# A change to a kernel

A Trainium2 kernel in raw Bass for eight cores. Each change is traced through the code before it is run; then its result is given, and at the end why.

## The inputs

From the reference program:

~~~python
kernel_name = 'mk_seq_preln_d1_jaxref_1024_02a35d'
def setup_inputs(seed: int = 0):
    np.random.seed(seed)
    _w = jnp.asarray
    def _L0_attn_setup():
        import jax, jax.numpy as jnp
        import numpy as np
        import math
        D_KEY = 64
        D_VALUE = 64
        NUM_HEADS = 16
        D_MODEL = D_VALUE * NUM_HEADS
        key = jax.random.key(seed)
        ks = jax.random.split(key, 5)
        B, N = (2, 2048)
        s = 1.0 / math.sqrt(D_MODEL)
        return {'x': jax.random.normal(ks[0], (B, N, D_MODEL), dtype=jnp.float32), 'Wq': jax.random.normal(ks[1], (D_MODEL, D_KEY * NUM_HEADS), dtype=jnp.float32) * s, 'Wk': jax.random.normal(ks[2], (D_MODEL, D_KEY * NUM_HEADS), dtype=jnp.float32) * s, 'Wv': jax.random.normal(ks[3], (D_MODEL, D_MODEL), dtype=jnp.float32) * s, 'Wp': jax.random.normal(ks[4], (D_MODEL, D_MODEL), dtype=jnp.float32) * s}
    _L0_attn_in = _L0_attn_setup()
    def _L0_ffn_setup():
        import jax, jax.numpy as jnp
        import numpy as np
        D_MODEL = 1024
        key = jax.random.key(seed)
        k_x, k_w, k_a1, k_a2 = jax.random.split(key, 4)
        x = jax.random.normal(k_x, (4, 2048, D_MODEL), dtype=jnp.float32)
        weight = jax.random.normal(k_w, (D_MODEL, D_MODEL), dtype=jnp.float32) * 0.02
        aux_weight1 = jax.random.normal(k_a1, (D_MODEL, D_MODEL), dtype=jnp.float32) * 0.02
        aux_weight2 = jax.random.normal(k_a2, (D_MODEL, D_MODEL), dtype=jnp.float32) * 0.02
        bias = jnp.zeros((D_MODEL,), dtype=jnp.float32)
        return {'x': x, 'weight': weight, 'aux_weight1': aux_weight1, 'aux_weight2': aux_weight2, 'bias': bias}
    _L0_ffn_in = _L0_ffn_setup()
    _d = {
        "L0_attn_x": _L0_attn_in["x"],
        "L0_attn_Wq": _L0_attn_in["Wq"],
        "L0_attn_Wk": _L0_attn_in["Wk"],
        "L0_attn_Wv": _L0_attn_in["Wv"],
        "L0_attn_Wp": _L0_attn_in["Wp"],
        "L0_ffn_weight": _L0_ffn_in["weight"],
        "L0_ffn_aux_weight1": _L0_ffn_in["aux_weight1"],
        "L0_ffn_aux_weight2": _L0_ffn_in["aux_weight2"],
        "L0_ffn_bias": _L0_ffn_in["bias"],
    }
    _x0 = _d["L0_attn_x"]
    _d["L0_attn_x"] = jax.random.normal(jax.random.fold_in(jax.random.key(seed), 1), (8, 2048, 1024), dtype=_x0.dtype)
    del _x0
    return _d
~~~

## The kernel

This version passes the check below.

~~~python
import contextlib
from collections import deque
import numpy as np
import ml_dtypes
import concourse.bass as bass
import concourse.mybir as mybir
from concourse.bass_utils import run_bass_kernel_spmd
F32 = mybir.dt.float32
BF16 = mybir.dt.bfloat16
AF = mybir.ActivationFunctionType
ALU = mybir.AluOpType
AX = mybir.AxisListType
N = 2048
D = 1024
NT = N // 128
NK = D // 128
NP = 8
EPS = 1e-5
VW = 96
PW = 66
TA = 4 * PW
GA = TA + 128
QC = 256
NSLOT = 3
BATCH = 2
NPB = 4
NXN = 4
NCQ = N // QC
MPI = 1024 // (2 * QC)
NU = NT // MPI
NQT = QC // 128
NPV = (NQT + 1) // 2
NFILL = 8 - 2 * NSLOT - NPV
class Sem:
    def __init__(self, handle, step):
        self.h = handle
        self.step = step
        self.n = 0
    def inc(self, instr):
        instr.then_inc(self.h, self.step)
        self.n += self.step
        return (self, self.n)
def build_program():
    nc = bass.Bass("TRN2", target_bir_lowering=False)
    x_d = nc.dram_tensor("x", [N, D], F32, kind="ExternalInput").ap()
    wqkv_d = nc.dram_tensor("wqkv", [3, NP, 128, NK * 128], F32, kind="ExternalInput").ap()
    big_d = {}
    for wn in ("w1t", "w2", "w3", "wp"):
        big_d[wn] = nc.dram_tensor(wn, [128, NK * D], F32, kind="ExternalInput").ap()
    bias_d = nc.dram_tensor("bias", [1, D], F32, kind="ExternalInput").ap()
    identb_d = nc.dram_tensor("identb", [128, 128], BF16, kind="ExternalInput").ap()
    identf_d = nc.dram_tensor("identf", [128, 128], F32, kind="ExternalInput").ap()
    out_d = nc.dram_tensor("out", [N, D], F32, kind="ExternalOutput").ap()
    ctx = contextlib.ExitStack()
    E = ctx.enter_context
    with ctx:
        def sb(name, cols, dt):
            return E(nc.sbuf_tensor(name, [128, cols], dt))
        S = sb("S", NK * N, BF16)
        aoT = sb("aoT", NP * N, BF16)
        qT = [sb(f"qT{i}", N, BF16) for i in range(2)]
        kT = [sb(f"kT{i}", N, BF16) for i in range(2)]
        v = [sb(f"v{i}", NT * 2 * VW, BF16) for i in range(2)]
        P = [sb(f"P{i}", 1024, BF16) for i in range(NPB)]
        wsl = [[sb(f"w{n}{i}", NK * 128, BF16) for i in range(2)] for n in "qkv"]
        bufA = sb("bufA", NK * D, BF16)
        bufB = sb("bufB", NK * D, BF16)
        bufC = sb("bufC", NK * D, BF16)
        xs = sb("xs", 6 * D, F32)
        xn = [sb(f"xn{i}", D, BF16) for i in range(NXN)]
        ao = [sb(f"ao{i}", QC, BF16) for i in range(2)]
        sq = [sb(f"sq{i}", N, BF16) for i in range(2)]
        identb = sb("identb_sb", 128, BF16)
        identf = sb("identf_sb", 128, F32)
        onesb = sb("onesb", 1, BF16)
        sixteenth = sb("sixteenth", 128, F32)
        biasb = sb("biasb", D, F32)
        mhalf = sb("mhalf", 1, F32)
        st6 = [sb(f"st6_{i}", 12, F32) for i in range(4)]
        mv = sb("mv", 2 * NT, F32)
        ve = sb("ve", NT, F32)
        rs = sb("rs", NT, F32)
        rs1 = sb("rs1", NT, F32)
        nm = sb("nm", NT, F32)
        ngm = sb("ngm", NT, F32)
        mv2 = sb("mv2", 2 * NT, F32)
        ve2 = sb("ve2", NT, F32)
        rs2 = sb("rs2", NT, F32)
        nm2 = sb("nm2", NT, F32)
        gm = sb("gm", 2, F32)
        g2 = sb("g2", 1, F32)
        cb = [sb(f"cb{i}", 1, F32) for i in range(2)]
        rc = [sb(f"rc{i}", 2 * NQT, F32) for i in range(2)]
        S_k = S[:].rearrange("p (k n) -> p k n", k=NK)
        ao_k = aoT[:].rearrange("p (k n) -> p k n", k=NP)
        A_k = bufA[:].rearrange("p (k n) -> p k n", k=NK)
        B_k = bufB[:].rearrange("p (k n) -> p k n", k=NK)
        A_h = bufA[:].rearrange("p (h k n) -> p h k n", h=2, k=NK)
        B_e = bufB[:].rearrange("p (e k n) -> p e k n", e=NK, k=NK)
        C_k = bufC[:].rearrange("p (k n) -> p k n", k=NK)
        wsl_k = [[w[:].rearrange("p (k n) -> p k n", k=NK) for w in ws] for ws in wsl]
        v_h = [t[:].rearrange("p (g c) -> p g c", c=VW) for t in v]
        aoT_f = aoT[:].bitcast(F32)
        bufC_f = bufC[:].bitcast(F32)
        x_tile = [aoT_f[:, D * t:D * (t + 1)] for t in range(8)]
        x_tile += [xs[:, D * t:D * (t + 1)] for t in range(6)]
        x_tile += [bufC_f[:, D * t:D * (t + 1)] for t in range(2)]
        S_f = S[:].bitcast(F32)
        xn2T = [S[:, 1024 * i:1024 * (i + 1)].rearrange("p (k n) -> p k n", k=NK) for i in range(3)]
        th = [S_f[:, 2048 + 1024 * i:2048 + 1024 * (i + 1)] for i in range(3)]
        sc = [E(nc.psum_tensor(f"sc{i}", [128, 1024], F32)) for i in range(NSLOT)]
        pv = [E(nc.psum_tensor(f"pv{i}", [128, 512], F32)) for i in range(NPV)]
        fl = [E(nc.psum_tensor(f"fl{i}", [128, 512], F32)) for i in range(NFILL)]
        bank = []
        for t in sc:
            bank += [t[:, 0:512], t[:, 512:1024]]
        PV0 = len(bank)
        bank += [t[:] for t in pv]
        FL0 = len(bank)
        bank += [t[:] for t in fl]
        bank_b = [b.bitcast(BF16) for b in bank]
        bank_free = [None] * 8
        TE, VE, SE, SP, GP = nc.tensor, nc.vector, nc.scalar, nc.sync, nc.gpsimd
        def esem(name):
            return Sem(E(nc.semaphore(name)), 1)
        def dsem(name):
            return Sem(E(nc.semaphore(name)), 16)
        s_te, s_ve, s_se, s_gp = esem("s_te"), esem("s_ve"), esem("s_se"), esem("s_gp")
        d_c = dsem("d_c")
        d_b = dsem("d_b")
        d_x = [dsem(f"d_x{t}") for t in range(NT)]
        d_w = [[dsem(f"d_w{n}{i}") for i in range(2)] for n in "qkv"]
        d_A = [dsem(f"d_A{i}") for i in range(4)]
        d_B = [dsem(f"d_B{i}") for i in range(4)]
        d_C = [dsem(f"d_C{i}") for i in range(4)]
        d_o = [dsem(f"d_o{i}") for i in range(3)]
        waited = {}
        def need(eng, *tokens):
            for tok in tokens:
                if tok is None:
                    continue
                sem, n = tok
                if waited.get((eng, sem), 0) < n:
                    eng.wait_ge(sem.h, n)
                    waited[(eng, sem)] = n
        for t in range(NT):
            x_rows = x_d[128 * t:128 * (t + 1), :]
            d_x[t].inc(SP.dma_start(x_tile[t], x_rows))
        x_in = [(d_x[t], 16) for t in range(NT)]
        d_c.inc(SE.dma_start(identb[:], identb_d))
        const_in = d_c.inc(SE.dma_start(identf[:], identf_d))
        def load_slice(n, p):
            return d_w[n][p % 2].inc(GP.dma_start(wsl[n][p % 2][:], wqkv_d[n, p]))
        w_in = {}
        half_in = s_gp.inc(GP.memset(mhalf[:], -0.5))
        need(SE, half_in)
        s_se.inc(SE.activation(nm2[:, 0:1], mhalf[:, 0:1], AF.Identity))
        GP.memset(sixteenth[:], -1.0 / 16.0)
        GP.memset(onesb[:], 1.0)
        for i in range(2):
            gp_ones = s_gp.inc(GP.memset(v[i][:], 1.0))
        def load_quarter(dst, sems, wn, i, after):
            need(GP, *after)
            return sems[i].inc(GP.dma_start(dst[:, 2048 * i:2048 * (i + 1)], big_d[wn][:, 2048 * i:2048 * (i + 1)]))
        quarters = deque()
        ring = {"banks": list(range(8)), "i": 0}
        def next_bank():
            b = ring["banks"][ring["i"] % len(ring["banks"])]
            ring["i"] += 1
            need(TE, bank_free[b])
            return b
        S_in = [[] for _ in range(4)]
        k_in, q_in, v_in = {}, {}, {}
        proj_mm = {}
        sq_in = {}
        g_mm = {}
        def proj_mms(n, p, g, b):
            need(TE, w_in[(n, p)], *S_in[g])
            for k in range(NK):
                ins = TE.matmul(bank[b], wsl_k[n][p % 2][:, k, :], S_k[:, k, 512 * g:512 * (g + 1)],
                                start=(k == 0), stop=(k == NK - 1))
                if k < NK - 1:
                    yield 1
            proj_mm[(n, p)] = s_te.inc(ins)
        def evict_qk(n, p, g, b, eng, sem):
            dst = (qT, kT)[n][p % 2][:, 512 * g:512 * (g + 1)]
            need(eng, proj_mm[(n, p)], qk_done.get(p - 2))
            (q_in, k_in)[n][(p, g)] = bank_free[b] = sem.inc(
                SE.copy(dst, bank[b]) if eng is SE else VE.tensor_copy(dst, bank[b]))
        def square(n, p, g):
            src = (qT, kT)[n][p % 2][:, 512 * g:512 * (g + 1)]
            need(VE, (q_in, k_in)[n][(p, g)], g_mm.get((n, p - 1)))
            sq_in[(n, p, g)] = s_ve.inc(VE.tensor_mul(sq[n][:, 512 * g:512 * (g + 1)], src, src))
        soon = []
        def unit_k(p, g):
            b = next_bank()
            yield from proj_mms(1, p, g, b)
            evict_qk(1, p, g, b, VE, s_ve)
            soon.append(lambda: square(1, p, g))
        def unit_q(p, g):
            b = next_bank()
            yield from proj_mms(0, p, g, b)
            evict_qk(0, p, g, b, VE, s_ve)
            soon.append(lambda: square(0, p, g))
        def v_mms(p, g, b):
            need(TE, w_in[(2, p)], *S_in[g])
            for j in range(4):
                t = 4 * g + j
                for k in range(NK):
                    ins = TE.matmul(bank[b][:, 128 * j:128 * (j + 1)], S_k[:, k, 128 * t:128 * (t + 1)],
                                    wsl_k[2][p % 2][:, k, :], start=(k == 0), stop=(k == NK - 1),
                                    skip_group_check=True)
                    if (j, k) != (3, NK - 1):
                        yield 0.25
            proj_mm[(2, p)] = s_te.inc(ins)
        def evict_v(p, g, b, eng, sem):
            dst = v_h[p % 2][:, 8 * g:8 * (g + 1), 0:64]
            src = bank[b].rearrange("p (g c) -> p g c", c=64)
            need(eng, proj_mm[(2, p)], pv_done.get(p - 2), gp_ones)
            v_in[(p, g)] = bank_free[b] = sem.inc(
                SE.copy(dst, src) if eng is SE else VE.tensor_copy(dst, src))
        def unit_v(p, g):
            b = next_bank()
            yield from v_mms(p, g, b)
            evict_v(p, g, b, VE, s_ve)
        def run(unit):
            for _ in unit:
                pass
        g_in = {}
        cb_in = {}
        def guard1(p, b, own):
            for n in range(2):
                need(TE, gp_ones, bank_free[b], *[sq_in[(n, p, g)] for g in range(4)])
                for t in range(NT):
                    ins = TE.matmul(bank[b][:, GA + NT * n + t:GA + NT * n + t + 1],
                                    sq[n][:, 128 * t:128 * (t + 1)],
                                    onesb[:], start=own, stop=True, skip_group_check=True)
                g_mm[(n, p)] = s_te.inc(ins)
            def evict():
                need(VE, g_mm[(1, p)], g_in.get("gm_read"))
                g_in["gm"] = bank_free[b] = s_ve.inc(VE.tensor_reduce(
                    gm[:], bank[b][:, GA:GA + 2 * NT].rearrange("p (n t) -> p n t", n=2), AX.X, ALU.max))
            return evict
        def guard2(p, b, own):
            need(TE, g_in["gm"], const_in, bank_free[b])
            mm = g_in["gm_read"] = s_te.inc(TE.matmul(bank[b][0:2, TA:TA + 128], gm[:], identf[:],
                                                      start=own, stop=True, skip_group_check=True))
            def evict():
                need(VE, mm, g_in.get("g2_read"))
                m = g_in["g2"] = s_ve.inc(VE.reduce_max(g2[0:2, :], bank[b][0:2, TA:TA + 128], axis=AX.X))
                if not own:
                    need(VE, m)
                    m = s_ve.inc(VE.memset(bank[b][:, TA:TA + 128], 0.0))
                bank_free[b] = m
            return evict
        def guard3(p, b, own):
            need(TE, g_in["g2"], gp_ones, bank_free[b])
            mm = g_in["g2_read"] = s_te.inc(TE.matmul(bank[b][:, GA:GA + 1], sixteenth[0:2, :], g2[0:2, :],
                                                      start=own, stop=True, skip_group_check=True))
            def evict():
                need(VE, mm, exp_done.get(p - 2))
                cb_in[p] = bank_free[b] = s_ve.inc(VE.tensor_copy(cb[p % 2][:], bank[b][:, GA:GA + 1]))
            return evict
        fold = {"w12": [], "w123": {}}
        def unit_w12(e, ch):
            b = next_bank()
            assert A_in[(ch, 3)] and B_in[e | 1]
            for k in range(NK):
                need(TE, A_in[(ch, k // 2)], B_in[e | 1])
                ins = TE.matmul(bank[b], B_e[:, e, k, :], A_h[:, ch, k, :], start=(k == 0), stop=(k == NK - 1))
                if k < NK - 1:
                    yield 1
            fold["w12_mm"] = s_te.inc(ins)
            need(VE, fold["w12_mm"])
            fold["w12_in"] = bank_free[b] = s_ve.inc(
                VE.tensor_copy(C_k[:, e, 512 * ch:512 * (ch + 1)], bank[b]))
            if (e, ch) == (0, 0):
                for i in range(4):
                    quarters.append(lambda t, i=i: load_half_quarter(1, i, [fold["w12_mm"], t]))
            if (e, ch) == (NK - 1, 1):
                fold["w3_in"] = []
                for i in range(4):
                    quarters.append(lambda t, i=i: fold["w3_in"].append(
                        load_quarter(bufA, d_A, "w3", i, [fold["w12_mm"], t])))
        def unit_w123(ct, fh):
            b = next_bank()
            need(TE, fold["w12_in"])
            for k in range(NK):
                need(TE, fold["w3_in"][k // 2])
                ins = TE.matmul(bank[b], C_k[:, k, 128 * ct:128 * (ct + 1)],
                                A_k[:, k, 512 * fh:512 * (fh + 1)], start=(k == 0), stop=(k == NK - 1))
                if k < NK - 1:
                    yield 1
            fold["w123_mm"] = s_te.inc(ins)
            need(VE, fold["w123_mm"], fold["w12_mm"])
            fold["w123_in"] = bank_free[b] = s_ve.inc(
                VE.tensor_copy(B_k[:, ct, 512 * fh:512 * (fh + 1)], bank[b]))
            if (ct, fh) == (NK - 1, 1):
                fold["wp_in"] = []
                for i in range(4):
                    quarters.append(lambda t, i=i: fold["wp_in"].append(
                        load_quarter(bufC, d_C, "wp", i, [fold["w123_mm"], t])))
        qk_mm, exp_in, pv_mm = {}, {}, {}
        qk_done, exp_done, pv_done = {}, {}, {}
        norm_in, ao_mm, aoT_in = {}, {}, {}
        iters = [(p, c, u) for p in range(NP) for c in range(NCQ) for u in range(NU)]
        def emit_qk(t):
            p, c, u = iters[t]
            s = t % NSLOT
            need(TE, bank_free[2 * s], bank_free[2 * s + 1])
            need(TE, q_in[(p, (QC * c) // 512)])
            for i in range(MPI):
                m = MPI * u + i
                need(TE, k_in[(p, m // 4)])
                for h in range(2):
                    ins = TE.matmul(sc[s][:, 512 * h + QC * i:512 * h + QC * (i + 1)],
                                    kT[p % 2][64 * h:64 * (h + 1), 128 * m:128 * (m + 1)],
                                    qT[p % 2][64 * h:64 * (h + 1), QC * c:QC * (c + 1)],
                                    start=True, stop=True, tile_position=(64 * h, 0),
                                    skip_group_check=True)
            qk_mm[t] = s_te.inc(ins)
            qk_done[p] = qk_mm[t]
        def emit_exp(t):
            p, c, u = iters[t]
            s = t % NSLOT
            need(SE, qk_mm[t], cb_in[p], pv_mm.get(t - NPB))
            exp_in[t] = s_se.inc(SE.activation(P[t % NPB][:], sc[s][:], AF.Exp,
                                               bias=cb[p % 2][:], scale=0.125))
            bank_free[2 * s] = bank_free[2 * s + 1] = exp_done[p] = exp_in[t]
        def emit_pv(t):
            p, c, u = iters[t]
            need(TE, exp_in[t], bank_free[PV0])
            for i in range(MPI):
                m = MPI * u + i
                need(TE, v_in[(p, m // 4)])
                for qt in range(NQT):
                    for h in range(2):
                        col = PW * (qt * 2 + h)
                        off = 512 * h + QC * i + 128 * qt
                        ins = TE.matmul(bank[PV0][:, col:col + 65],
                                        P[t % NPB][:, off:off + 128],
                                        v[p % 2][:, VW * (2 * m + h):VW * (2 * m + h) + 65],
                                        start=(u == 0 and i == 0 and qt == 0 and h == 0),
                                        stop=(u == NU - 1 and i == MPI - 1), skip_group_check=True)
            pv_mm[t] = s_te.inc(ins)
            pv_done[p] = pv_mm[t]
        def emit_norm(p, c):
            i = (p * NCQ + c) % 2
            nb = 2 * NQT
            need(VE, pv_done[p], norm_in.get((p * NCQ + c) - 2))
            sums = bank[PV0][:, 0:PW * nb].rearrange("p (g c) -> p g c", c=PW)
            m = s_ve.inc(VE.reciprocal(rc[i][:], sums[:, :, 64]))
            need(VE, m, ao_mm.get((p * NCQ + c) - 2))
            norm_in[p * NCQ + c] = bank_free[PV0] = s_ve.inc(VE.tensor_tensor(
                ao[i][:].rearrange("p (g c) -> p g c", c=64), sums[:, :, 0:64],
                rc[i][:].unsqueeze(2).to_broadcast([128, nb, 64]), ALU.mult))
        def turn_half(p, c, qt):
            i = (p * NCQ + c) % 2
            area = bank[PV0][:, TA:TA + 128]
            need(TE, norm_in[p * NCQ + c], const_in, bank_free[PV0])
            mm = ao_mm[p * NCQ + c] = s_te.inc(TE.matmul(area, ao[i][:, 128 * qt:128 * (qt + 1)], identb[:],
                                                         start=False, stop=True, skip_group_check=True))
            need(VE, mm)
            m = aoT_in[(p, c)] = s_ve.inc(VE.tensor_copy(
                ao_k[:, p, QC * c + 128 * qt:QC * c + 128 * (qt + 1)], area))
            if qt < NQT - 1:
                need(VE, m)
                m = s_ve.inc(VE.memset(area, 0.0))
            bank_free[PV0] = m
        def turn_last(p, c, b):
            i = (p * NCQ + c) % 2
            need(TE, norm_in[p * NCQ + c], const_in)
            for qt in range(NQT):
                ins = TE.transpose(bank_b[b][:, 128 * qt:128 * (qt + 1)],
                                   ao[i][:, 128 * qt:128 * (qt + 1)], identb[:])
            mm = ao_mm[p * NCQ + c] = s_te.inc(ins)
            need(VE, mm)
            aoT_in[(p, c)] = bank_free[b] = s_ve.inc(
                VE.tensor_copy(ao_k[:, p, QC * c:QC * (c + 1)], bank_b[b][:, 0:QC]))
        xr = {}
        x1_in, add_done, x2_in, xn2_in, t2_mm, xn2T_in, ff_mm, tanh_in, th_in, out_in = ({} for _ in range(10))
        xn_read = {}
        wp_add = {}
        stage = {"tail": False}
        late = []
        norm_later = []
        def scalar_soon(thunk):
            if stage["tail"]:
                thunk()
            else:
                late.append(thunk)
        def reload(t):
            need(SP, add_done.get(t - 6), xn_in[8 + t % 6])
            xr[t] = d_x[t].inc(SP.dma_start(xs[:, D * (t % 6):D * (t % 6 + 1)], x_d[128 * t:128 * (t + 1), :]))
        def x1_tile(t):
            return xs[:, D * (t % 6):D * (t % 6 + 1)]
        def emit_base(t):
            need(GP, xr[t], rs1_in)
            x1_in[t] = s_gp.inc(GP.tensor_scalar(x1_tile(t), x1_tile(t), rs1[:, t:t + 1], nm[:, t:t + 1],
                                                 ALU.mult, ALU.add))
        early = {}
        def wp_mms(t, fh, b, ks):
            for k in ks:
                ins = TE.matmul(bank[b], ao_k[:, k, 128 * t:128 * (t + 1)],
                                C_k[:, k, 512 * fh:512 * (fh + 1)], start=(k == ks[0]), stop=(k == ks[-1]))
                if k != ks[-1]:
                    yield 1
            mm = s_te.inc(ins)
            need(VE, mm, x1_in[t], early.get((t, fh)))
            xh = x1_tile(t)[:, 512 * fh:512 * (fh + 1)]
            wp_add[(t, fh)] = bank_free[b] = s_ve.inc(VE.tensor_add(xh, xh, bank[b]))
        def unit_wp_early(t, fh):
            b = next_bank()
            need(TE, *fold["wp_in"], aoT_in[(NP - 2, (128 * t) // QC)])
            yield from wp_mms(t, fh, b, range(NP - 1))
            early[(t, fh)] = wp_add[(t, fh)]
        def unit_wp(t, fh):
            b = next_bank()
            need(TE, *fold["wp_in"], aoT_in[(NP - 1, (128 * t) // QC)])
            yield from wp_mms(t, fh, b, range(NP - 1, NP) if (t, fh) in early else range(NP))
            if stage["tail"]:
                x1_stats(t, fh)
            else:
                soon.append(lambda: x1_stats(t, fh))
        def x1_stats(t, fh):
            need(VE, wp_add[(t, fh)])
            st = st6[t % 4]
            m = s_ve.inc(VE.bn_stats(st[:, 6 * fh:6 * (fh + 1)], x1_tile(t)[:, 512 * fh:512 * (fh + 1)]))
            if fh == 1:
                need(VE, m)
                m = s_ve.inc(VE.bn_aggr(mv2[:, 2 * t:2 * t + 2], st[:]))
                need(VE, m)
                m = s_ve.inc(VE.tensor_scalar(ve2[:, t:t + 1], mv2[:, 2 * t + 1:2 * t + 2], EPS, None, ALU.add))
                need(GP, m, gp_ones)
                m = s_gp.inc(GP.tensor_tensor(rs2[:, t:t + 1], ve2[:, t:t + 1], mhalf[:, 0:1], ALU.pow))
                need(GP, m)
                m = s_gp.inc(GP.tensor_scalar(nm2[:, t:t + 1], mv2[:, 2 * t:2 * t + 1], rs2[:, t:t + 1],
                                              -1.0, ALU.mult, ALU.mult))
                def normalise():
                    if stage["tail"]:
                        need(SE, m, xn_read.get(t - NXN), wp_add[(t, 1)])
                        xn2_in[t] = s_se.inc(SE.activation(xn[t % NXN][:], x1_tile(t), AF.Identity,
                                                           bias=nm2[:, t:t + 1], scale=rs2[:, t:t + 1]))
                    else:
                        need(GP, m, xn_read.get(t - NXN), wp_add[(t, 1)])
                        xn2_in[t] = s_gp.inc(GP.tensor_scalar(xn[t % NXN][:], x1_tile(t), rs2[:, t:t + 1],
                                                              nm2[:, t:t + 1], ALU.mult, ALU.add))
                if stage["tail"]:
                    norm_later.append(normalise)
                else:
                    normalise()
        def unit_t2(t):
            b = next_bank()
            need(TE, xn2_in[t])
            for k in range(NK):
                ins = TE.transpose(bank_b[b][:, 128 * k:128 * (k + 1)], xn[t % NXN][:, 128 * k:128 * (k + 1)],
                                   identb[:])
                if k < NK - 1:
                    yield 0.25
            xn_read[t] = s_te.inc(ins)
            eng, sem = (SE, s_se) if stage["tail"] else (VE, s_ve)
            need(eng, xn_read[t], ff_mm.get(t - 3), proj_mm[(0, NP - 1)], proj_mm[(1, NP - 1)],
                 proj_mm[(2, NP - 1)])
            dst, src = S[:, 1024 * (t % 3):1024 * (t % 3 + 1)], bank_b[b][:, 0:1024]
            xn2T_in[t] = bank_free[b] = sem.inc(SE.copy(dst, src) if stage["tail"] else VE.tensor_copy(dst, src))
        def last_tile():
            t = NT - 1
            sums = []
            def add_and_store(h, c0, w, m):
                need(VE, m)
                m = s_ve.inc(VE.tensor_add(h, h, x1_tile(t)[:, c0:c0 + w]))
                need(SP, m)
                d_o[t % 3].inc(SP.dma_start(out_d[128 * t:128 * (t + 1), c0:c0 + w], h))
            for c0, w in ((0, 512), (512, 256), (768, 256)):
                b = next_bank()
                need(TE, fold["w123_in"], xn2T_in[t])
                for k in range(NK):
                    ins = TE.matmul(bank[b][:, 0:w], xn2T[t % 3][:, k, :], B_k[:, k, c0:c0 + w],
                                    start=(k == 0), stop=(k == NK - 1))
                ff_mm[t] = s_te.inc(ins)
                need(VE, ff_mm[t], out_in.get(t - 3), bias_in)
                h = th[t % 3][:, c0:c0 + w]
                m = bank_free[b] = s_ve.inc(VE.tensor_add(h, bank[b][:, 0:w], biasb[:, c0:c0 + w]))
                need(SE, m)
                m = s_se.inc(SE.activation(h, h, AF.Tanh))
                sums.append((h, c0, w, m))
                if c0 == 768:
                    for args in sums:
                        add_and_store(*args)
            return
            yield
        def unit_ff(t, fh):
            b = next_bank()
            need(TE, fold["w123_in"], xn2T_in[t])
            for k in range(NK):
                ins = TE.matmul(bank[b], xn2T[t % 3][:, k, :], B_k[:, k, 512 * fh:512 * (fh + 1)],
                                start=(k == 0), stop=(k == NK - 1))
                if k < NK - 1:
                    yield 1
            ff_mm[t] = s_te.inc(ins)
            need(VE, ff_mm[t], out_in.get(t - 3), bias_in)
            h = th[t % 3][:, 512 * fh:512 * (fh + 1)]
            m0 = bank_free[b] = s_ve.inc(VE.tensor_add(h, bank[b], biasb[:, 512 * fh:512 * (fh + 1)]))
            def rest():
                need(SE, m0)
                m = s_se.inc(SE.activation(h, h, AF.Tanh))
                need(GP, m, wp_add[(t, fh)])
                add_done[t] = s_gp.inc(GP.tensor_add(h, h, x1_tile(t)[:, 512 * fh:512 * (fh + 1)]))
                if fh == 1:
                    need(SP, add_done[t])
                    out_in[t] = d_o[t % 3].inc(SP.dma_start(out_d[128 * t:128 * (t + 1), :], th[t % 3]))
                    if t + 6 < NT:
                        reload(t + 6)
            scalar_soon(rest)
        t1_mm = {}
        xn_in = {}
        xn1 = [xn[i] if i < NXN else P[i - NXN] for i in range(2 * NXN)]
        def ln1_tile(t):
            need(VE, x_in[t])
            st = st6[t % 4]
            for h in range(2):
                m = s_ve.inc(VE.bn_stats(st[:, 6 * h:6 * (h + 1)], x_tile[t][:, 512 * h:512 * (h + 1)]))
            need(VE, m)
            m = s_ve.inc(VE.bn_aggr(mv[:, 2 * t:2 * t + 2], st[:]))
            need(VE, m)
            s_ve.inc(VE.tensor_scalar(ngm[:, t:t + 1], mv[:, 2 * t:2 * t + 1], -1.0, None, ALU.mult))
            m = s_ve.inc(VE.tensor_scalar(ve[:, t:t + 1], mv[:, 2 * t + 1:2 * t + 2], EPS, None, ALU.add))
            need(GP, m, gp_ones)
            m = s_gp.inc(GP.tensor_tensor(rs[:, t:t + 1], ve[:, t:t + 1], mhalf[:, 0:1], ALU.pow))
            if t % 4 == 0:
                need(GP, m)
                nm_in[t] = s_gp.inc(GP.tensor_tensor(nm[:, t:t + 1], ngm[:, t:t + 1], rs[:, t:t + 1], ALU.mult))
                return
            eng, sem = (VE, s_ve) if t == NT - 1 else (GP, s_gp)
            need(eng, m, t1_mm.get(t - 2 * NXN))
            xn_in[t] = sem.inc(eng.tensor_scalar(xn1[t % (2 * NXN)][:], x_tile[t], ngm[:, t:t + 1],
                                                 rs[:, t:t + 1], ALU.add, ALU.mult))
        nm_in = {}
        def ln1_se(t):
            need(SE, nm_in[t], t1_mm.get(t - 2 * NXN))
            xn_in[t] = s_se.inc(SE.activation(xn1[t % (2 * NXN)][:], x_tile[t], AF.Identity,
                                              bias=nm[:, t:t + 1], scale=rs[:, t:t + 1]))
        def ln1_turn(t, eng, sem):
            b = next_bank()
            need(TE, xn_in[t], const_in)
            for k in range(NK):
                ins = TE.transpose(bank_b[b][:, 128 * k:128 * (k + 1)],
                                   xn1[t % (2 * NXN)][:, 128 * k:128 * (k + 1)], identb[:])
            t1_mm[t] = s_te.inc(ins)
            need(eng, t1_mm[t])
            dst = S_k[:, :, 128 * t:128 * (t + 1)]
            src = bank_b[b][:, 0:1024].rearrange("p (k n) -> p k n", k=NK)
            bank_free[b] = sem.inc(SE.copy(dst, src) if eng is SE else VE.tensor_copy(dst, src))
            S_in[t // 4].append(bank_free[b])
        def first_proj(n, p, g):
            b = next_bank()
            run(v_mms(p, g, b) if n == 2 else proj_mms(n, p, g, b))
            return b
        need(TE, const_in)
        for _ in range(20):
            TE.matmul(bank[7][:, 0:128], identb[:], identb[:], start=True, stop=True)
        need(GP, x_in[0])
        w_in[(1, 0)] = load_slice(1, 0)
        for t in range(4):
            ln1_tile(t)
            if t == 0:
                ln1_se(0)
            if t == 1:
                w_in[(0, 0)] = load_slice(0, 0)
            ln1_turn(t, SE, s_se)
            for _ in range((8, 12, 14, 8)[t]):
                TE.matmul(bank[7][:, 0:128], identb[:], identb[:], start=True, stop=True)
        w_in[(2, 0)] = load_slice(2, 0)
        for g in range(NT // 4 - 1):
            t0 = 4 * g + 4
            ln1_tile(t0)
            ln1_tile(t0 + 1)
            ln1_se(t0)
            bk = first_proj(1, 0, g)
            bq = first_proj(0, 0, g)
            evict_qk(1, 0, g, bk, SE, s_se)
            ln1_turn(t0, SE, s_se)
            evict_qk(0, 0, g, bq, SE, s_se)
            ln1_turn(t0 + 1, SE, s_se)
            ln1_tile(t0 + 2)
            ln1_tile(t0 + 3)
            if g == 0:
                w_in[(1, 1)] = load_slice(1, 1)
                ln1_turn(6, SE, s_se)
                ln1_turn(7, SE, s_se)
                evict_v(0, 0, first_proj(2, 0, 0), SE, s_se)
            elif g == 1:
                bv = first_proj(2, 0, 1)
                ln1_turn(10, SE, s_se)
                evict_v(0, 1, bv, SE, s_se)
                ln1_turn(11, SE, s_se)
                evict_qk(1, 1, 0, first_proj(1, 1, 0), SE, s_se)
            else:
                for h in range(3):
                    square(1, 0, h)
                    square(0, 0, h)
                ln1_turn(14, SE, s_se)
                bv = first_proj(2, 0, 2)
                ln1_turn(15, VE, s_ve)
                evict_v(0, 2, bv, SE, s_se)
                evict_qk(1, 1, 1, first_proj(1, 1, 1), SE, s_se)
        b = first_proj(1, 0, 3)
        evict_qk(1, 0, 3, b, VE, s_ve)
        square(1, 0, 3)
        b = first_proj(0, 0, 3)
        evict_qk(0, 0, 3, b, SE, s_se)
        square(0, 0, 3)
        evict_qk(1, 1, 2, first_proj(1, 1, 2), SE, s_se)
        ring["banks"] = [7, 4, 5, 6]
        ring["i"] = 0
        b = next_bank()
        values = v_mms(0, 3, b)
        for _ in range(8):
            next(values)
        guard1(0, next_bank(), True)()
        for t in range(BATCH):
            emit_qk(t)
        guard2(0, next_bank(), True)()
        for _ in range(8):
            next(values)
        guard3(0, next_bank(), True)()
        run(values)
        evict_v(0, 3, b, VE, s_ve)
        for g in range(3):
            square(1, 1, g)
        need(GP, x_in[NT - 1])
        for n in (0, 2):
            w_in[(n, 1)] = load_slice(n, 1)
        A_in, B_in = {}, {}
        def load_half_quarter(ch, i, after):
            need(GP, *after)
            c0 = 4096 * ch + 1024 * i
            A_in[(ch, i)] = d_A[i].inc(GP.dma_start(bufA[:, c0:c0 + 1024], big_d["w1t"][:, c0:c0 + 1024]))
        def load_columns(e, after):
            need(GP, *after)
            B_in[e] = d_B[e // 2].inc(GP.dma_start(bufB[:, 1024 * e:1024 * (e + 1)],
                                                   big_d["w2"][:, 1024 * e:1024 * (e + 1)]))
        for i in range(4):
            quarters.append(lambda t, i=i: load_half_quarter(0, i, [t]))
        for e in range(NK):
            quarters.append(lambda t, e=e: load_columns(e, [t]))
        need(VE, xn_in[NT - 4], xn_in[NT - 2])
        s_ve.inc(VE.tensor_mul(nm[:], ngm[:], rs[:]))
        rs1_in = s_ve.inc(VE.tensor_scalar(rs1[:], rs[:], 1.0, None, ALU.add))
        ring["banks"] = [FL0]
        units = deque()
        cur = []
        def advance(cost):
            while not cur and units:
                unit = units.popleft()
                c = next(unit, None)
                if c is not None:
                    cur.append(unit)
                    cost -= c
            while cur and cost > 0:
                c = next(cur[0], None)
                if c is None:
                    cur.pop()
                else:
                    cost -= c
        def finish():
            if cur:
                run(cur.pop())
        folds = deque()
        for j in range(16):
            folds.append(lambda j=j: unit_w12(j % NK, j // NK))
        for j in range(16):
            folds.append(lambda j=j: unit_w123(j // 2, j % 2))
        N_FOLD = [8, 4, 4, 4, 4, 4, 4]
        def queue_pair(p):
            if p > 0:
                units.append(unit_v(p, 3))
            if p + 1 == NP:
                for t, fh in ((4, 1), (5, 0), (5, 1)):
                    units.append(unit_wp_early(t, fh))
                return
            mine = [folds.popleft() for _ in range(N_FOLD[p])]
            keys = [lambda g=g: unit_k(p + 1, g) for g in range(3 if p == 0 else 0, 4)]
            queries = [lambda g=g: unit_q(p + 1, g) for g in range(4)]
            values = [lambda g=g: unit_v(p + 1, g) for g in range(3)]
            for make in mine + keys + queries + values if p == NP - 2 else keys + queries + values + mine:
                units.append(make())
        LAG = 3
        def end_step(t):
            while norm_later:
                norm_later.pop(0)()
            if 6 <= t + 2 < NT:
                scalar_soon(lambda: emit_base(t + 2))
            return
            yield
        def push_tail(t):
            units.append(unit_wp(t, 0))
            if t >= LAG:
                units.append(unit_ff(t - LAG, 0))
            units.append(unit_wp(t, 1))
            if t >= LAG:
                units.append(unit_ff(t - LAG, 1))
            if t >= 1:
                units.append(unit_t2(t - 1))
            units.append(end_step(t))
        def push_chunk(c):
            for t in range((QC * c) // 128, (QC * (c + 1)) // 128):
                push_tail(t)
        guards = {(5, 0): guard1, (6, 0): guard2, (7, 0): guard3}
        late_guards = {(6, 2): guard1, (7, 0): guard2, (7, 2): guard3}
        n_iter = len(iters)
        PERP = NCQ * NU
        for t0 in range(0, n_iter, BATCH):
            p, c, u = iters[t0]
            step = u // BATCH
            if t0 % PERP == 0:
                queue_pair(p)
                if p == NP - 2:
                    need(SP, pv_mm[t0 - 1])
                    for t in range(6):
                        reload(t)
                        emit_base(t)
            if (p, c, step) == (1, 3, 0):
                bias_in = d_b.inc(GP.dma_start(biasb[:], bias_d.partition_broadcast(128)))
            if (step == 0 and c in ((5, 6, 7) if p == 0 else (1, 2, 3))) and p + 2 < NP:
                n = (1, 0, 2)[(c - 1) % 4]
                need(GP, proj_mm[(n, p)], pv_mm.get(t0 - 1))
                w_in[(n, p + 2)] = load_slice(n, p + 2)
            if quarters and (step == 1 or (p == 0 and step == 3)):
                quarters.popleft()(pv_mm.get(t0 - 1))
            for t in range(t0, t0 + BATCH):
                emit_exp(t)
            while late:
                late.pop(0)()
            for t in range(t0 + BATCH, min(t0 + 2 * BATCH, n_iter)):
                emit_qk(t)
            if cur and step % 2:
                finish()
            else:
                advance(4)
            for t in range(t0, t0 + BATCH):
                emit_pv(t)
            prev = (p, c - 1) if c else (p - 1, NCQ - 1)
            guard = (late_guards if p == NP - 2 else guards).get((c, step))
            evict = guard(p + 1, PV0, False) if guard and p + 1 < NP else None
            if step in (1, 2) and prev[0] >= 0:
                turn_half(*prev, step - 1)
                if step == 2 and p == NP - 1 and c:
                    push_chunk(c - 1)
            if evict:
                evict()
            if step == NU // BATCH - 1:
                emit_norm(p, c)
            while soon:
                soon.pop(0)()
        finish()
        while soon:
            soon.pop(0)()
        while late:
            late.pop(0)()
        stage["tail"] = True
        ring["banks"] = list(range(8))
        ring["i"] = 0
        for _ in range(2):
            run(units.popleft())
        turn_last(NP - 1, NCQ - 1, next_bank())
        push_chunk(NCQ - 1)
        for t, fh in ((NT - 3, 0), (NT - 3, 1), (NT - 2, 0)):
            units.append(unit_ff(t, fh))
        units.append(unit_t2(NT - 1))
        units.append(unit_ff(NT - 2, 1))
        units.append(last_tile())
        while units:
            run(units.popleft())
        for s in d_o:
            SP.wait_ge(s.h, s.n)
        nc.all_engine_barrier()
    return nc
_NC_CACHE = {}
def _get_nc():
    if "nc" not in _NC_CACHE:
        _NC_CACHE["nc"] = build_program()
    return _NC_CACHE["nc"]
def _rows(w):
    w = np.asarray(w, dtype=np.float32)
    return np.ascontiguousarray(w.reshape(NK, 128, -1).transpose(1, 0, 2).reshape(128, -1))
def _columns(w, parts):
    w = np.asarray(w, dtype=np.float32)
    return np.ascontiguousarray(w.reshape(NK, 128, parts, -1).transpose(1, 2, 0, 3).reshape(128, -1))
def _slices(w):
    w = np.asarray(w, dtype=np.float32)
    return w.reshape(NK, 128, NP, 128).transpose(2, 1, 0, 3).reshape(NP, 128, NK * 128)
def kernel(L0_attn_x, L0_attn_Wq, L0_attn_Wk, L0_attn_Wv, L0_attn_Wp,
           L0_ffn_weight, L0_ffn_aux_weight1, L0_ffn_aux_weight2, L0_ffn_bias):
    x = np.ascontiguousarray(np.asarray(L0_attn_x, dtype=np.float32))
    shared = {
        "wqkv": np.ascontiguousarray(np.stack([_slices(L0_attn_Wq), _slices(L0_attn_Wk), _slices(L0_attn_Wv)])),
        "wp": _rows(L0_attn_Wp),
        "w1t": _columns(np.asarray(L0_ffn_weight, dtype=np.float32).T, 2),
        "w2": _columns(L0_ffn_aux_weight1, NK),
        "w3": _rows(L0_ffn_aux_weight2),
        "bias": np.ascontiguousarray(np.asarray(L0_ffn_bias, dtype=np.float32).reshape(1, D)),
        "identb": np.eye(128, dtype=ml_dtypes.bfloat16),
        "identf": np.eye(128, dtype=np.float32),
    }
    nc = _get_nc()
    in_maps = [{"x": np.ascontiguousarray(x[b]), **shared} for b in range(8)]
    res = run_bass_kernel_spmd(nc, in_maps, core_ids=list(range(8)))
    return np.stack([r["out"] for r in res.results], axis=0)
~~~

## The check

Each version is built for the chip and then run in the instruction-level simulator with its race detector on. The run must end, and the outputs must be finite and agree with the reference within bounds. A version can fail by a data race, a semaphore race, a deadlock, NaN or inf, wrong values, a read of memory that it has not written, or a refusal by the build. The simulator fills memory that was never written with NaN and refuses most reads of bytes that still belong to an earlier tile.

## Change 1, to the kernel above

~~~diff
--- before.py
+++ after.py
@@ -398,6 +398,7 @@
             need(GP, xr[t], rs1_in)
             x1_in[t] = s_gp.inc(GP.tensor_scalar(x1_tile(t), x1_tile(t), rs1[:, t:t + 1], nm[:, t:t + 1],
                                                  ALU.mult, ALU.add))
+        xn2T_half = {}
         early = {}
         def wp_mms(t, fh, b, ks):
             for k in ks:
@@ -462,19 +463,26 @@
             need(eng, xn_read[t], ff_mm.get(t - 3), proj_mm[(0, NP - 1)], proj_mm[(1, NP - 1)],
                  proj_mm[(2, NP - 1)])
             dst, src = S[:, 1024 * (t % 3):1024 * (t % 3 + 1)], bank_b[b][:, 0:1024]
+            if t == NT - 1:
+                xn2T_in[t] = s_se.inc(SE.copy(dst[:, 0:512], src[:, 0:512]))
+                xn2T_half[t] = bank_free[b] = s_se.inc(SE.copy(dst[:, 512:1024], src[:, 512:1024]))
+                return
             xn2T_in[t] = bank_free[b] = sem.inc(SE.copy(dst, src) if stage["tail"] else VE.tensor_copy(dst, src))
         def last_tile():
             t = NT - 1
             sums = []
             def add_and_store(h, c0, w, m):
-                need(VE, m)
-                m = s_ve.inc(VE.tensor_add(h, h, x1_tile(t)[:, c0:c0 + w]))
+                eng, sem = (GP, s_gp) if w == 512 else (VE, s_ve)
+                need(eng, m)
+                m = sem.inc(eng.tensor_add(h, h, x1_tile(t)[:, c0:c0 + w]))
                 need(SP, m)
                 d_o[t % 3].inc(SP.dma_start(out_d[128 * t:128 * (t + 1), c0:c0 + w], h))
             for c0, w in ((0, 512), (512, 256), (768, 256)):
                 b = next_bank()
                 need(TE, fold["w123_in"], xn2T_in[t])
                 for k in range(NK):
+                    if k == NK // 2:
+                        need(TE, xn2T_half[t])
                     ins = TE.matmul(bank[b][:, 0:w], xn2T[t % 3][:, k, :], B_k[:, k, c0:c0 + w],
                                     start=(k == 0), stop=(k == NK - 1))
                 ff_mm[t] = s_te.inc(ins)
@@ -587,8 +595,9 @@
             if g == 0:
                 w_in[(1, 1)] = load_slice(1, 1)
                 ln1_turn(6, SE, s_se)
+                bv = first_proj(2, 0, 0)
                 ln1_turn(7, SE, s_se)
-                evict_v(0, 0, first_proj(2, 0, 0), SE, s_se)
+                evict_v(0, 0, bv, SE, s_se)
             elif g == 1:
                 bv = first_proj(2, 0, 1)
                 ln1_turn(10, SE, s_se)
~~~

### Trace

1. The hunks in order.
 - Hunk 1 adds an empty dict, `xn2T_half`, in the build scope.
 - Hunk 2a, in `unit_t2`, splits the PSUM-to-S copy for t = 15 into two ScalarE copies of 512 bf16 columns. `xn2T_in[15]` is the first and `xn2T_half[15]`, also `bank_free[b]`, the second.
 - Hunk 2b, in `add_and_store`, moves the w = 512 residual add from VectorE to GpSimd. It touches `th[0][:, 0:512]`, `xs`, s_gp and d_o[0].
 - Hunk 2c, in `last_tile`, adds a TensorE wait at k = 4 on `xn2T_half[15]`.
 - Hunk 3 at g = 0 issues `first_proj(2, 0, 0)` before `ln1_turn(7, ...)`, with its eviction still after that turn. It touches two PSUM banks of the ring.

2. Hunk 2a: are engine and semaphore right? The new branch hardcodes SE and s_se. `unit_t2(NT - 1)` is appended after `stage["tail"] = True`, and `(SE, s_se) if stage["tail"]` gives the same engine. Hence `need(eng, xn_read[t], ff_mm.get(t - 3), ...)` puts its waits on the queue that runs both copies. The name `xn2T_half` is bound while the program is being built, before the closures run, and the early `return` merely ends the generator.

3. Does the split fall on the right columns? `xn2T[0]` is `S[:, 0:1024]` as "p (k n)" with k = 8, so n = 128. Columns 0:512 are k = 0..3 and 512:1024 are k = 4..7. The source is a [128, 512] fp32 bank seen as 1024 bf16, and its second half starts at byte 1024, aligned for a bf16 read. Transpose k wrote `128 * k` onward, so each half receives its own blocks. Both halves together cover all 1024 columns, leaving no stale part.

4. Could the copies overwrite S while an earlier tile still reads it? Slot 15 % 3 = 0 was last used by t = 12. `push_tail(15)` queues wp(15,0), ff(12,0), wp(15,1), ff(12,1), t2(14). After it come ff(13,0), ff(13,1), ff(14,0), t2(15), ff(14,1) and last_tile. By t2(15), `ff_mm[12]` is the token of ff(12,1), whose s_te value also covers ff(12,0). ScalarE waits for it before the first copy; the second follows on the same queue. The slot is free.

5. Hunk 2c on TensorE. For c0 = 0, k = 0: wait for s_se ≥ n (first copy), then k = 0..3 read columns 0:512. Meanwhile ScalarE may write 512:1024, which are disjoint bytes. At k = 4 the wait is s_se ≥ n+1, and k = 4..7 read the second half. For c0 = 512 and c0 = 768 both waits are already recorded in `waited`, and TensorE has really passed them. No read of k ≥ 4 precedes the wait. A wait between two matmuls of one group does not touch the accumulation flags: start stays at k = 0, stop at k = 7.

6. Is there a PSUM bank conflict between the pending ScalarE read and those matmuls? t2(15) takes ring bank b, ff(14,1) takes b+1, and the three rounds of last_tile take b+2, b+3 and b+4 modulo 8. None is b. `bank_free[b]` holds the later copy's token anyway, and that covers the first copy. For a bank owned by an earlier unit, `next_bank` waits for its token. No other reader takes `xn2T_in[15]`: `unit_ff` is never queued with t = 15.

7. Could the new TensorE wait block for ever? The second copy waits only on what the first already waited for. Those are the transposes of tile 15 and older matmuls, all earlier on TensorE. ScalarE has issued it before any tanh of last_tile. No cycle forms.

8. Hunk 2b: is the add legal on GpSimd? The operands are `th[0]` (an fp32 view of S) and `xs`, both in SBUF, so the PSUM ban does not apply. `GP.tensor_add` with the same kinds of operand is used in `rest`. An instruction with two SBUF inputs on VectorE may contend with GpSimd for the port, but the Trainium skill (SBUF page) describes that as blocking, not corruption.

9. Are the bytes GpSimd reads ordered? It reads h after `need(GP, m)`, where m is the s_se token of the tanh. That tanh waited on the s_ve token of the bias add, so VE write, SE write and GP write form a chain. The other input, x1_tile(15)[:, 0:512], was last written by VectorE as `wp_add[(15, 0)]`, and add_and_store waits for no such token. Is that hole real? `x1_stats(15, 1)` runs earlier and issues `need(GP, m, gp_ones)`, with m the s_ve token of the ve2 instruction. That value is above the one for wp_add(15,0), issued earlier on VectorE, a strict FIFO whose later operations here wait on the earlier ones. GpSimd has therefore passed it. The chain through the bias add, which is later on VectorE, also covers it.

10. Who writes those bytes afterwards? `reload` stops at t + 6 < 16, so nobody rewrites xs slot 15 % 6 = 3. ScalarE's normalise of tile 15 only reads it. On VectorE, the c0 = 512 and 768 adds touch h columns 512:768 and 768:1024, disjoint from GpSimd's 0:512.

11. The store: `need(SP, m)` now names the s_gp token returned by `sem.inc`, so sync waits for the GpSimd add to complete. The three stores use d_o[0] and disjoint output columns. VectorE's wait on `out_in[12]` comes before the bias adds on which all three stores depend, so none of their increments can fill that wait. The last wait asks for the full total `s.n`. `th[0]` reuse is closed by `out_in.get(t - 3)`. GpSimd's queue beforehand holds the add of ff(14,1), whose tanh was issued earlier; nothing waits backwards.

12. Hunk 3, banks: turns 0..3 take 0, 1, 2, 3; bk = 4, bq = 5, turn 4 = 6, turn 5 = 7, turn 6 = 0. Now bv = 1 and turn 7 = 2, formerly the reverse. `bank_free[1]` and `bank_free[2]` are the ScalarE copies of turns 1 and 2, both issued, so TensorE's wait is valid. Between the projection and `evict_v` only turn 7 asks for a bank, and gets 2. Bank 1 cannot be handed out before `bank_free[1]` is updated. g = 1 continues at 3 as before.

13. Hunk 3, data: `v_mms` waits for `w_in[(2, 0)]`, queued on GpSimd after tile 3, and for `S_in[0]`, complete with four tokens. Turn 7 waits for `xn_in[7]`, produced by GpSimd without any dependence on that projection (`t1_mm.get(-1)` is None). `evict_v` waits for `proj_mm[(2, 0)]`, which turn 7 does not overwrite. On ScalarE the order is copy 6, copy 7, copy V; on TensorE V, then turn 7. Every consumer waits on work issued earlier, so no deadlock. The four V groups in bank 1 run one after another, each closed before the next start, so clearing the bank's bits harms no open sum.

14. Weighing: no fault was found on any path. The riskiest access is GpSimd's read of x1_tile(15) with no explicit `wp_add` token. It is closed by `need(GP, m, gp_ones)` in x1_stats(15, 1) and by the tanh chain. Next comes the half-tile read, closed by `need(TE, xn2T_half[t])` at k = 4. Arithmetic is the same apart from the engine of one fp32 add. The forecast is that the version passes.

Verdict before the run: it passes the check (chance of passing: 95 in 100).

### Result

The version passed the check.

## Why change 1 passed

A near version failed with a data race:

~~~text
PsumBankConflict: PSUM bank conflict (core 0): Activation READ(fl0) and the earlier DVE READ(fl0) both use PSUM bank 7, partitions 0-31, and nothing orders them: the earlier instruction is DVE instruction #744 and engine Activation is only synchronized with DVE instructions through #743.
Prior Instruction I-13209 : DVE TensorCopy out=[dt.bfloat16@S_set:[[16384, 128], [1, 512]]] in=[dt.bfloat16@fl0_set:[[1024, 128], [1, 512]]]  update:S[s_ve]++1
Current Instruction I-13210 : ACT TensorCopy out=[dt.bfloat16@S_set+512:[[16384, 128], [1, 512]]] in=[dt.bfloat16@fl0_set+512:[[1024, 128], [1, 512]]]  update:S[s_se]++1
~~~

From that version to this one:

~~~diff
--- before.py
+++ after.py
@@ -465,7 +465,5 @@
             dst, src = S[:, 1024 * (t % 3):1024 * (t % 3 + 1)], bank_b[b][:, 0:1024]
             if t == NT - 1:
-                need(VE, xn_read[t], ff_mm.get(t - 3), proj_mm[(0, NP - 1)], proj_mm[(1, NP - 1)],
-                     proj_mm[(2, NP - 1)])
-                xn2T_in[t] = s_ve.inc(VE.tensor_copy(dst[:, 0:512], src[:, 0:512]))
+                xn2T_in[t] = s_se.inc(SE.copy(dst[:, 0:512], src[:, 0:512]))
                 xn2T_half[t] = bank_free[b] = s_se.inc(SE.copy(dst[:, 512:1024], src[:, 512:1024]))
                 return
~~~

The easiest place to break is the split copy out of PSUM in `unit_t2`. For t = 15 both halves of `bank_b[b]` sit in one 2 KiB bank on all partitions, and both copies wait only for `xn_read[t]` and older matmuls. Here `xn2T_in[t] = s_se.inc(SE.copy(dst[:, 0:512], src[:, 0:512]))` puts the first half on ScalarE, ahead of the second `SE.copy`. One in-order engine does both reads, so no second engine is in the bank.

The near version had `VE.tensor_copy(dst[:, 0:512], src[:, 0:512])` there and the same `SE.copy` after it. No wait joined the two. The message names that pair: DVE I-13209 reading `fl0_set` and Activation I-13210 reading `fl0_set+512`, bank 7, with Activation synchronized with DVE only through #743 while the copy is #744. Disjoint columns and two reads do not help.

The rule comes from the message and from the Trainium skill's PSUM page: two engines on one bank × quadrant collide, ScalarE read with VectorE read included, at disjoint columns too. That page measured wrong data and status 1004 for such overlaps; the near version on a chip is not run. The kernel before the change used a single copy, so the pair did not exist.

The trace in hindsight. The forecast was right. Step 2 decided it: ScalarE's waits sit "on the queue that runs both copies". Steps 3 to 5 then close the columns, the slot reuse and the wait at k = 4. Recounted and matching: byte 1024 for the second half, slots 15 % 3 = 0 and 15 % 6 = 3, banks bv = 1 and turn 7 = 2.

One gap remains. Step 6 tested the copies against the matmuls of later banks but never asked whether two engines read bank b itself, and step 14 ranked the GpSimd read as riskiest. The pass supports the GpSimd add, the half-tile wait and the moved projection under the simulator's detector. No step rested on left-out lines.

To carry over. When one PSUM evacuation is split into two copies, check that both run on one engine or that a semaphore orders them, because reads by ScalarE and VectorE in the same bank and quadrant collide even on disjoint columns.
